# Startup loads of the token weights and first patch tile, their waits on the tensor engine, and the filler matmul counts

A Trainium2 kernel in raw Bass, reviewed for correctness before it was run.

## The reference

~~~python
import numpy as np
import jax
import jax.numpy as jnp
def _softmax(x, axis=-1):
    return jax.nn.softmax(x, axis=axis)
def _gelu(x):
    return jax.nn.gelu(x, approximate=True)
def _silu(x):
    return jax.nn.silu(x)
def _sigmoid(x):
    return jax.nn.sigmoid(x)
def _layernorm(x, axis=-1, eps=1e-05):
    m = jnp.mean(x, axis=axis, keepdims=True)
    v = jnp.var(x, axis=axis, keepdims=True)
    return (x - m) / jnp.sqrt(v + eps)
def _scatter_add(tgt, idx, src, axis=0):
    return tgt.at[idx].add(src)
def _segment_sum(src, seg, n):
    return jax.ops.segment_sum(src, seg, n)
kernel_name = 'mk_vit_tower_d1_tok_img768_r4_a71a41'
def setup_inputs(seed: int=0):
    np.random.seed(seed)
    _w = jnp.asarray
    def _rec_inputs():
        import jax
        import jax.numpy as jnp
        _rk = jax.random.key(seed)
        x = -0.00016672 + 0.999947 * jax.random.normal(jax.random.fold_in(_rk, 1), (32, 3, 96, 96), jnp.float32)
        return x
    x = _rec_inputs()
    def _L0_tok_setup():
        import jax, jax.numpy as jnp
        import numpy as np
        PH = PW = 16
        key = jax.random.key(seed)
        k1, k2, k3 = jax.random.split(key, 3)
        B, C, H, W_ = (64, 3, 96, 96)
        embed_dim = 192
        patch_dim = C * PH * PW
        x = jax.random.normal(k1, (B, C, H, W_), dtype=jnp.float32)
        W = jax.random.normal(k2, (embed_dim, patch_dim), dtype=jnp.float32) * 0.02
        b = jax.random.normal(k3, (embed_dim,), dtype=jnp.float32) * 0.02
        return {'x': x, 'W': W, 'b': b}
    _L0_tok_all = _L0_tok_setup()
    _L0_tok_in = {k: v for k, v in _L0_tok_all.items() if k in ('W', 'b')}
    del _L0_tok_all
    def _L0_attn_setup():
        import jax, jax.numpy as jnp
        import numpy as np
        EPS = 1e-05
        B, T, C = (8, 512, 192)
        H = 4 * C
        LAYER_ID, N_LAYER = (4, 12)
        def _ln(x, w, b):
            mu = x.mean(-1, keepdims=True)
            var = ((x - mu) ** 2).mean(-1, keepdims=True)
            return (x - mu) / jnp.sqrt(var + EPS) * w + b
        def _wkv_scan(w, k, v):
            a0 = jnp.zeros(k.shape[1:], k.dtype)
            b0 = jnp.zeros_like(a0)
            m0 = jnp.full_like(a0, -1e+38)
            def step(carry, kv):
                a, b, m = carry
                kt, vt = kv
                mm = jnp.maximum(m + w, kt)
                e1 = jnp.exp(m + w - mm)
                e2 = jnp.exp(kt - mm)
                return ((e1 * a + e2 * vt, e1 * b + e2, mm), (a, b, m))
            _, (A, Bd, M) = jax.lax.scan(step, (a0, b0, m0), (k, v))
            return (A, Bd, M)
        def bi_wkv(w, u, k, v):
            kt = jnp.swapaxes(k, 0, 1)
            vt = jnp.swapaxes(v, 0, 1)
            af, bf, mf = _wkv_scan(w, kt, vt)
            ab, bb, mb = _wkv_scan(w, kt[::-1], vt[::-1])
            ab, bb, mb = (ab[::-1], bb[::-1], mb[::-1])
            kk = kt + u
            M = jnp.maximum(jnp.maximum(mf, mb), kk)
            ef = jnp.exp(mf - M)
            eb = jnp.exp(mb - M)
            ec = jnp.exp(kk - M)
            y = (ef * af + eb * ab + ec * vt) / (ef * bf + eb * bb + ec)
            return jnp.swapaxes(y, 0, 1)
        key = jax.random.key(seed)
        ks = jax.random.split(key, 9)
        x = jax.random.normal(ks[0], (B, T, C), jnp.float32)
        r01 = LAYER_ID / (N_LAYER - 1)
        h = np.arange(C, dtype=np.float64)
        decay = (-5.0 + 8.0 * (h / (C - 1)) ** (0.7 + 1.3 * r01)).astype(np.float32)
        zigzag = ((np.arange(C) + 1) % 3 - 1).astype(np.float32) * 0.5
        first = (np.float32(np.log(0.3)) + zigzag).astype(np.float32)
        s = 0.02
        return {'x': x, 'ln1_w': jnp.ones((C,), jnp.float32), 'ln1_b': jnp.zeros((C,), jnp.float32), 'ln2_w': jnp.ones((C,), jnp.float32), 'ln2_b': jnp.zeros((C,), jnp.float32), 'decay': jnp.asarray(decay), 'first': jnp.asarray(first), 'Wk_a': s * jax.random.normal(ks[1], (C, C), jnp.float32), 'Wv_a': s * jax.random.normal(ks[2], (C, C), jnp.float32), 'Wr_a': s * jax.random.normal(ks[3], (C, C), jnp.float32), 'Wo_a': s * jax.random.normal(ks[4], (C, C), jnp.float32), 'Wk_f': s * jax.random.normal(ks[5], (H, C), jnp.float32), 'Wv_f': s * jax.random.normal(ks[6], (C, H), jnp.float32), 'Wr_f': s * jax.random.normal(ks[7], (C, C), jnp.float32)}
    _L0_attn_all = _L0_attn_setup()
    _L0_attn_in = {k: v for k, v in _L0_attn_all.items() if k in ('ln1_w', 'ln1_b', 'ln2_w', 'ln2_b', 'decay', 'first', 'Wk_a', 'Wv_a', 'Wr_a', 'Wo_a', 'Wk_f', 'Wv_f', 'Wr_f')}
    del _L0_attn_all
    def _L0_ffn_setup():
        import jax, jax.numpy as jnp
        import numpy as np
        B, N, D, H, E, HID, TOPK = (8, 197, 192, 12, 8, 768, 2)
        def _layernorm(x, w, b, eps=1e-05):
            mu = jnp.mean(x, axis=-1, keepdims=True)
            var = jnp.mean((x - mu) ** 2, axis=-1, keepdims=True)
            return (x - mu) * jax.lax.rsqrt(var + eps) * w + b
        key = jax.random.key(seed)
        ks = jax.random.split(key, 8)
        s = 0.02
        return {'x': jax.random.normal(ks[0], (B, N, D), jnp.float32), 'norm1_w': jnp.ones((D,), jnp.float32), 'norm1_b': jnp.zeros((D,), jnp.float32), 'qkv_w': jax.random.normal(ks[1], (3 * D, D), jnp.float32) * s, 'qkv_b': jnp.zeros((3 * D,), jnp.float32), 'proj_w': jax.random.normal(ks[2], (D, D), jnp.float32) * s, 'proj_b': jnp.zeros((D,), jnp.float32), 'norm2_w': jnp.ones((D,), jnp.float32), 'norm2_b': jnp.zeros((D,), jnp.float32), 'w_gate': jax.random.normal(ks[3], (D, E), jnp.float32) * s, 'W1': jax.random.normal(ks[4], (E, D, HID), jnp.float32) * s, 'b1': jnp.zeros((E, HID), jnp.float32), 'W2': jax.random.normal(ks[5], (E, HID, D), jnp.float32) * s, 'b2': jnp.zeros((E, D), jnp.float32)}
    _L0_ffn_all = _L0_ffn_setup()
    _L0_ffn_in = {k: v for k, v in _L0_ffn_all.items() if k in ('norm1_w', 'norm1_b', 'qkv_w', 'qkv_b', 'proj_w', 'proj_b', 'norm2_w', 'norm2_b', 'w_gate', 'W1', 'b1', 'W2', 'b2')}
    del _L0_ffn_all
    return {'x': x, 'L0_tok_W': _L0_tok_in['W'], 'L0_tok_b': _L0_tok_in['b'], 'L0_attn_ln1_w': _L0_attn_in['ln1_w'], 'L0_attn_ln1_b': _L0_attn_in['ln1_b'], 'L0_attn_ln2_w': _L0_attn_in['ln2_w'], 'L0_attn_ln2_b': _L0_attn_in['ln2_b'], 'L0_attn_decay': _L0_attn_in['decay'], 'L0_attn_first': _L0_attn_in['first'], 'L0_attn_Wk_a': _L0_attn_in['Wk_a'], 'L0_attn_Wv_a': _L0_attn_in['Wv_a'], 'L0_attn_Wr_a': _L0_attn_in['Wr_a'], 'L0_attn_Wo_a': _L0_attn_in['Wo_a'], 'L0_attn_Wk_f': _L0_attn_in['Wk_f'], 'L0_attn_Wv_f': _L0_attn_in['Wv_f'], 'L0_attn_Wr_f': _L0_attn_in['Wr_f'], 'L0_ffn_norm1_w': _L0_ffn_in['norm1_w'], 'L0_ffn_norm1_b': _L0_ffn_in['norm1_b'], 'L0_ffn_qkv_w': _L0_ffn_in['qkv_w'], 'L0_ffn_qkv_b': _L0_ffn_in['qkv_b'], 'L0_ffn_proj_w': _L0_ffn_in['proj_w'], 'L0_ffn_proj_b': _L0_ffn_in['proj_b'], 'L0_ffn_norm2_w': _L0_ffn_in['norm2_w'], 'L0_ffn_norm2_b': _L0_ffn_in['norm2_b'], 'L0_ffn_w_gate': _L0_ffn_in['w_gate'], 'L0_ffn_W1': _L0_ffn_in['W1'], 'L0_ffn_b1': _L0_ffn_in['b1'], 'L0_ffn_W2': _L0_ffn_in['W2'], 'L0_ffn_b2': _L0_ffn_in['b2']}
def reference(x, L0_tok_W, L0_tok_b, L0_attn_ln1_w, L0_attn_ln1_b, L0_attn_ln2_w, L0_attn_ln2_b, L0_attn_decay, L0_attn_first, L0_attn_Wk_a, L0_attn_Wv_a, L0_attn_Wr_a, L0_attn_Wo_a, L0_attn_Wk_f, L0_attn_Wv_f, L0_attn_Wr_f, L0_ffn_norm1_w, L0_ffn_norm1_b, L0_ffn_qkv_w, L0_ffn_qkv_b, L0_ffn_proj_w, L0_ffn_proj_b, L0_ffn_norm2_w, L0_ffn_norm2_b, L0_ffn_w_gate, L0_ffn_W1, L0_ffn_b1, L0_ffn_W2, L0_ffn_b2):
    import jax
    import jax.numpy as jnp
    def _L0_tok_ref(x, W, b):
        import jax, jax.numpy as jnp
        import numpy as np
        PH = PW = 16
        B, C, H, Wd = x.shape
        Hp, Wp = (H // PH, Wd // PW)
        patches = x.reshape(B, C, Hp, PH, Wp, PW)
        patches = patches.transpose(0, 2, 4, 1, 3, 5).reshape(B, Hp * Wp, C * PH * PW)
        return jnp.einsum('bnp,ep->bne', patches, W) + b
    def _L0_attn_ref(x, ln1_w, ln1_b, ln2_w, ln2_b, decay, first, Wk_a, Wv_a, Wr_a, Wo_a, Wk_f, Wv_f, Wr_f):
        import jax, jax.numpy as jnp
        import numpy as np
        EPS = 1e-05
        B, T, C = (8, 512, 192)
        H = 4 * C
        LAYER_ID, N_LAYER = (4, 12)
        def _ln(x, w, b):
            mu = x.mean(-1, keepdims=True)
            var = ((x - mu) ** 2).mean(-1, keepdims=True)
            return (x - mu) / jnp.sqrt(var + EPS) * w + b
        def _wkv_scan(w, k, v):
            a0 = jnp.zeros(k.shape[1:], k.dtype)
            b0 = jnp.zeros_like(a0)
            m0 = jnp.full_like(a0, -1e+38)
            def step(carry, kv):
                a, b, m = carry
                kt, vt = kv
                mm = jnp.maximum(m + w, kt)
                e1 = jnp.exp(m + w - mm)
                e2 = jnp.exp(kt - mm)
                return ((e1 * a + e2 * vt, e1 * b + e2, mm), (a, b, m))
            _, (A, Bd, M) = jax.lax.scan(step, (a0, b0, m0), (k, v))
            return (A, Bd, M)
        def bi_wkv(w, u, k, v):
            kt = jnp.swapaxes(k, 0, 1)
            vt = jnp.swapaxes(v, 0, 1)
            af, bf, mf = _wkv_scan(w, kt, vt)
            ab, bb, mb = _wkv_scan(w, kt[::-1], vt[::-1])
            ab, bb, mb = (ab[::-1], bb[::-1], mb[::-1])
            kk = kt + u
            M = jnp.maximum(jnp.maximum(mf, mb), kk)
            ef = jnp.exp(mf - M)
            eb = jnp.exp(mb - M)
            ec = jnp.exp(kk - M)
            y = (ef * af + eb * ab + ec * vt) / (ef * bf + eb * bb + ec)
            return jnp.swapaxes(y, 0, 1)
        Bn, Tn, Cn = x.shape
        h = _ln(x, ln1_w, ln1_b)
        k = h @ Wk_a.T
        v = h @ Wv_a.T
        sr = jax.nn.sigmoid(h @ Wr_a.T)
        y = bi_wkv(decay / Tn, first / Tn, k, v)
        x = x + sr * y @ Wo_a.T
        h = _ln(x, ln2_w, ln2_b)
        kf = jnp.square(jax.nn.relu(h @ Wk_f.T))
        x = x + jax.nn.sigmoid(h @ Wr_f.T) * (kf @ Wv_f.T)
        return x
    def _L0_ffn_ref(x, norm1_w, norm1_b, qkv_w, qkv_b, proj_w, proj_b, norm2_w, norm2_b, w_gate, W1, b1, W2, b2):
        import jax, jax.numpy as jnp
        import numpy as np
        B, N, D, H, E, HID, TOPK = (8, 197, 192, 12, 8, 768, 2)
        def _layernorm(x, w, b, eps=1e-05):
            mu = jnp.mean(x, axis=-1, keepdims=True)
            var = jnp.mean((x - mu) ** 2, axis=-1, keepdims=True)
            return (x - mu) * jax.lax.rsqrt(var + eps) * w + b
        Bx, Nx, C = x.shape
        hd = C // H
        scale = hd ** (-0.5)
        xn = _layernorm(x, norm1_w, norm1_b)
        qkv = (xn @ qkv_w.T + qkv_b).reshape(Bx, Nx, 3, H, hd).transpose(2, 0, 3, 1, 4)
        q, k, v = (qkv[0], qkv[1], qkv[2])
        attn = jax.nn.softmax(jnp.einsum('bhqd,bhkd->bhqk', q, k) * scale, axis=-1)
        o = jnp.einsum('bhqk,bhkd->bqhd', attn, v).reshape(Bx, Nx, C)
        x = x + (o @ proj_w.T + proj_b)
        xn2 = _layernorm(x, norm2_w, norm2_b).reshape(-1, C)
        T = xn2.shape[0]
        logits = xn2 @ w_gate
        top_vals, top_idx = jax.lax.top_k(logits, TOPK)
        gates = jax.nn.softmax(top_vals, axis=-1)
        gates_full = jnp.zeros((T, E), xn2.dtype).at[jnp.arange(T)[:, None], top_idx].add(gates)
        def body(acc, p):
            w1, bb1, w2, bb2, g = p
            h = jax.nn.gelu(xn2 @ w1 + bb1, approximate=False)
            return (acc + g[:, None] * (h @ w2 + bb2), None)
        moe_out, _ = jax.lax.scan(body, jnp.zeros_like(xn2), (W1, b1, W2, b2, gates_full.T))
        return x + moe_out.reshape(Bx, Nx, C)
    h = _L0_tok_ref(x, L0_tok_W, L0_tok_b)
    h = h + _L0_attn_ref(_layernorm(h, axis=-1), L0_attn_ln1_w, L0_attn_ln1_b, L0_attn_ln2_w, L0_attn_ln2_b, L0_attn_decay, L0_attn_first, L0_attn_Wk_a, L0_attn_Wv_a, L0_attn_Wr_a, L0_attn_Wo_a, L0_attn_Wk_f, L0_attn_Wv_f, L0_attn_Wr_f)
    h = h + _L0_ffn_ref(_layernorm(h, axis=-1), L0_ffn_norm1_w, L0_ffn_norm1_b, L0_ffn_qkv_w, L0_ffn_qkv_b, L0_ffn_proj_w, L0_ffn_proj_b, L0_ffn_norm2_w, L0_ffn_norm2_b, L0_ffn_w_gate, L0_ffn_W1, L0_ffn_b1, L0_ffn_W2, L0_ffn_b2)
    return h
_drawn_inputs = setup_inputs
def setup_inputs(seed=0):
    import zlib
    import numpy as np
    out = dict(_drawn_inputs(seed))
    spreads = {'L0_attn_ln1_w': (1.0, 0.6),
     'L0_attn_ln1_b': (0.0, 0.8),
     'L0_attn_ln2_w': (1.0, 0.6),
     'L0_attn_ln2_b': (0.0, 0.8),
     'L0_ffn_norm1_w': (1.0, 0.6),
     'L0_ffn_norm1_b': (0.0, 0.8),
     'L0_ffn_qkv_b': (0.0, 0.631),
     'L0_ffn_proj_b': (0.0, 0.581),
     'L0_ffn_norm2_w': (1.0, 0.6),
     'L0_ffn_norm2_b': (0.0, 2.0),
     'L0_ffn_b1': (0.0, 2.0),
     'L0_ffn_b2': (0.0, 0.815)}
    factors = {'L0_attn_decay': 8.0,
     'L0_attn_first': 31.191,
     'L0_attn_Wk_a': 8.0,
     'L0_attn_Wv_a': 8.0,
     'L0_attn_Wr_a': 8.0,
     'L0_attn_Wo_a': 8.0,
     'L0_attn_Wk_f': 3.219,
     'L0_attn_Wv_f': 2.953,
     'L0_attn_Wr_f': 8.0,
     'L0_ffn_qkv_w': 7.914,
     'L0_ffn_proj_w': 3.899,
     'L0_ffn_W1': 3.608}
    for name, (base, spread) in spreads.items():
        noise = np.random.default_rng([zlib.crc32(name.encode()), seed]).standard_normal(out[name].shape)
        drawn = base * np.exp(spread * noise) if base else spread * noise
        out[name] = jnp.asarray(drawn.astype(out[name].dtype))
    for name, factor in factors.items():
        out[name] = (out[name] * factor).astype(out[name].dtype)
    return out
~~~

## The kernel before

This version passed the check below.

Parts that the change does not touch are left out, as marked.

~~~python
from contextlib import ExitStack
import concourse.bass as bass
from concourse import mybir
F32 = mybir.dt.float32
I32 = mybir.dt.int32
U32 = mybir.dt.uint32
ALU = mybir.AluOpType
ACT = mybir.ActivationFunctionType
AX = mybir.AxisListType
B, NT, C = 32, 36, 192
TOK = B * NT
PD = 768
KP = PD // 128
G = 4
GI = B // G
GT = GI * NT
T = 128
TILES = TOK // T
C1 = C - 128
HID = 768
HB = HID // 128
NH, HD = 12, 16
HS = 3
NS = NH // HS
HW = HD + 1
SW = HS * HW
NR = C // 32
E = 8
MT = (2 * TOK + E * 127) // 128
FULL = 2 * TOK // 128
XW = 256 + E
EPS = 1e-5
FAR = -1e38
SPLIT = (0, 2, 4, 6, TILES)
BATCH = {"a": (0, 3, 5, 7, TILES), "2": SPLIT, "b": SPLIT, "g": SPLIT}
BT = 3
# ... lines 37 to 44 left out
def cuts(t, n):
    marks = sorted({T * t, T * t + T} | {x for x in range(0, TOK, n) if T * t < x < T * t + T})
    out = []
    for lo, hi in zip(marks, marks[1:]):
        a, b = lo - T * t, hi - T * t
        if a == 32 and b > 64:
            out += [(lo // n, 32, 64), (lo // n, 64, b)]
        else:
            out.append((lo // n, a, b))
    return out
WHOLE = 1.5 * 2.0 ** 30
WHOLE64 = 1.5 * 2.0 ** 29
CI = 16
IC = CI + CI // 2
PITCH = NT + 1
WL = IC * PITCH + 1
WS = WL + 1
WN = IC * NT
CONST = [("ident", 128), ("iota", 128), ("before", T), ("ones", T), ("head0", 8), ("head1", 4),
         ("slab", C), ("slot", MT + 1), ("token", TILES), ("spare", 1), ("keep", E * TILES),
         ("tile", TILES), ("power", 6)]
CHAN = ["ln1_w", "ln1_b", "ln2_w", "ln2_b", "n1_w", "n1_b", "n2_w", "n2_b", "decay", "first",
        "q_b", "k_b", "v_b"]
def offsets(parts):
    at, out = 0, {}
    for name, n in parts:
        out[name] = (at, n)
        at += n
    return out, at
CAT, CN = offsets(CONST)
VAT = {name: 2 * i for i, name in enumerate(CHAN)}
ORDER = """
tok:0 tok:1 tok:2 stats:a:0 apply:a:0 tok:3 tok:4 tok:5 turn:a:0 kvr:0:0 stats:a:1 apply:a:1 turn:a:1 kvr:0:1 wkv:0:0
wkv:0:1 kvr:1:0 wkv:0:2 kvr:1:1 sub:0:0 wexp:0:0 wexp:0:1 sub:0:1 wexp:0:2 wexp:0:3 wexp:0:4 wkv:0:3 tok:6 wkv:0:4
tok:7 tok:8 stats:a:2 stats:a:3 apply:a:2 apply:a:3 turn:a:2 turn:a:3 kvr:2:0 kvr:2:1 wexp:0:5 wkv:0:5 sum:0:0 wkv:0:6
sum:0:1 rc:0 wkv:0:7 kvr:0:2 kvr:0:3 wkv:1:0 wkv:1:1 wo:0 hx:0 wo:1 kvr:1:3 hx:1 sub:1:0 wexp:1:0 wexp:1:1 wkv:1:2
stats:2:0 kvr:1:2 sub:1:1 wkv:1:3 wexp:1:2 wexp:1:3 wexp:1:4 apply:2:0 turn:2:0 wkv:1:4 stats:2:1 kf:0:0 apply:2:1
kf:1:0 kf:2:0 kvr:2:2 kvr:2:3 wexp:1:5 wkv:1:5 sum:1:0 wkv:1:6 sum:1:1 rc:1 wkv:1:7 rv:0 rv:1 turn:2:1 wo:2 hx:2 ff:0
wo:3 hx:3 stats:2:2 stats:2:3 apply:2:2 apply:2:3 kf:0:1 kf:1:1 kf:2:1 turn:2:2 turn:2:3 stats:b:0 apply:b:0 turn:b:0
rv:2 rv:3 ff:1 kf:0:2 kf:1:2 kf:2:2 vt:0 stats:b:1 apply:b:1 turn:b:1 rv:4 qk:0 rv:5 spread:0:0 spread:1:0 kf:0:3
kf:1:3 kf:2:3 ff:2 stats:b:2 apply:b:2 turn:b:2 vl:0:0 vm:0:0 sc:0:0 sc:1:0 s:0 s:1 exp:0 exp:1 s:2 exp:2 s:3 s:4 s:5
exp:3 exp:4 rv:6 rv:7 exp:5 rv:8 ff:3 vt:1 pt:0 pt:1 vl:1:0 stats:b:3 qk:1 spread:1:1 spread:0:1 vt:2 apply:b:3
turn:b:3 pv:0 pv:1 pt:2 pt:3 ot:0 sc:0:1 s:6 sc:1:1 s:7 s:8 s:9 s:10 exp:6 exp:7 vm:1:0 qk:2 spread:1:2 s:11
spread:0:2 ot:1 pv:2 pv:3 vl:0:1 vl:1:1 exp:8 exp:9 exp:10 exp:11 vt:3 ot:2 sc:0:2 s:12 vm:0:1 vm:1:1 s:13 s:14 exp:12
exp:13 sc:1:2 s:15 s:16 s:17 pt:4 pt:5 qk:3 spread:0:3 ot:3 spread:1:3 pv:4 pv:5 pt:6 proj:0 stats:g:0 pt:7 ot:4 pv:6
ot:5 pv:7 vl:0:2 vl:1:2 apply:g:0 sc:0:3 s:18 exp:14 exp:15 exp:16 exp:17 s:19 s:20 s:21 vm:0:2 pt:8 pt:9 ot:6 ot:7
pv:8 exp:18 exp:19 exp:20 pv:9 proj:1 vm:1:2 exp:21 turn:g:0 sc:1:3 s:22 pt:10 stats:g:1 s:23 exp:22 vl:0:3 pt:11 ot:8
ot:9 exp:23 pv:10 pv:11 vl:1:3 logits:0 vm:0:3 ot:10 pt:12 apply:g:1 pt:13 base:0 proj:2 stats:g:2 ot:11 turn:g:1
vm:1:3 pv:12 pv:13 pt:14 pt:15 ot:12 ot:13 apply:g:2 pv:14 pv:15 turn:g:2 ot:14 ot:15 proj:3 stats:g:3 logits:1
logits:2 apply:g:3 base:1 base:2 base:3 turn:g:3 logits:3
"""
def schedule():
    return [tuple(int(x) if x.isdigit() and not (i == 1 and s[:5] in ("stats", "apply") or s[:4] == "turn" and i == 1) else x
                  for i, x in enumerate(s.split(":"))) for s in ORDER.split()]
FILL = "kvr:0:0=4 kvr:0:1=3 logits:2=3 turn:g:3=5 logits:3=3 rank=6 list=14 xt:0=5"
def fillers():
    return {s.split("=")[0]: int(s.split("=")[1]) for s in FILL.split()}
WKV_PARTS = 8
WARM = 4
TWICE = "2b"
ON_ACT = "a2 a3 20 21 22 23"
TOK_BY_ACT = range(5, TILES)
def kvr_blocks(w):
    return range(1) if w == 1 else range(2)
def kf_blocks(part):
    return range(2 * part, 2 * part + 2)
def jobs_of(step):
    kind, x = step[0], step[-1]
    if kind in ("tok", "rv"):
        return [(kind, x)]
    if kind == "turn":
        return [("turn", step[1], x, b) for b in range(2)]
    if kind == "sub":
        return [("sub", step[1], x, i) for i in range(3)]
    if kind == "sum":
        return [("sum", step[1], x, i) for i in range(3)]
    if kind == "kvr":
        return [("kvr", x, step[1], b) for b in kvr_blocks(step[1])]
    if kind == "wo":
        return [("wo", t) for t in tiles_of("2", x)]
    if kind == "kf":
        return [("kf", x, m) for m in kf_blocks(step[1])]
    if kind == "qk":
        return [("q", x), ("k", x), ("qk1", x)]
    if kind == "vt":
# ... lines 130 to 134 left out
    if kind == "proj":
        return [("proj", t) for t in tiles_of("g", x)]
    if kind == "logits":
        return [("lg", x)]
    return []
def moe_jobs():
    out = [("b1",), ("rank",), ("list",)]
    out += [("xt", 0), ("xt", 1), ("h", 0, 0), ("h", 0, 1)]
    for j in range(MT):
        if j + 1 < MT:
            out += [("h", j + 1, 0), ("h", j + 1, 1)]
        if j + 2 < MT:
            out.append(("xt", j + 2))
        out.append(("y", j))
    return out
def build(nc, xp, chan, const, tokw, tokb, kvrw, wow, kfw, rfw, vfw, qkvw, projw, projb, gatew,
          w1a, w1b, w2, b2, out):
    STEPS = schedule()
    JOBS = [j for s in STEPS for j in jobs_of(s)] + moe_jobs()
    NBANK = 8
    PLACE = {j: (n % NBANK, n // NBANK) for n, j in enumerate(JOBS)}
    LNS = [s[1:] for s in STEPS if s[0] == "stats"]
    APPLIED = [s[1:] for s in STEPS if s[0] == "apply"]
    BY_ACT = [s for s in APPLIED if f"{s[0]}{s[1]}" in ON_ACT.split()]
    BY_DVE = [s for s in APPLIED if s not in BY_ACT]
    TURNED = [s[1:] for s in STEPS if s[0] == "turn"]
    assert LNS and len(set(JOBS)) == len(JOBS)
    ctx = ExitStack()
    with ctx:
        def sb(name, shape, dt=F32):
            return ctx.enter_context(nc.sbuf_tensor(name, shape, dt))
        def sem(name):
            return ctx.enter_context(nc.semaphore(name))
        ARENA = 2 * E * HID + E * HB * C
# ... lines 169 to 174 left out
        K, KU, V, ER = ([carve(WS) for _ in range(2)] for _ in range(4))
        W, MF, MB, E1F, E1B, E2F, E2B, EVF, EVB = (carve(WS) for _ in range(9))
        P3 = carve(3 * WN)
        Z = [carve(WN) for _ in range(2)]
        TOKW = carve(KP * C)
        WOWODD = carve(C)
# ... lines 181 to 184 left out
        W2 = arena[:, 2 * E * HID:ARENA].rearrange("p (e n) -> p e n", e=E)
        patch = sb("patch", [128, G * KP * GT])
        XP = patch[:, :].rearrange("p (n k t) -> p n k t", n=TILES, k=KP)
        KW = GI * 2 * NT
        SG = GI // 2 * NH * NT
        HALFP = 2 * KW + SG
        KE = [patch[:, HALFP * i:HALFP * i + 2 * KW].rearrange("p (b n) -> p b n", b=2) for i in range(2)]
        SS = [patch[:, HALFP * i + 2 * KW:HALFP * (i + 1)].rearrange("p (q n) -> p q n", q=GI // 2) for i in range(2)]
        ffn = sb("ffn", [128, HB * BT * T + BT * C + 2 * HID])
        KF = ffn[:, 0:HB * BT * T].rearrange("p (m t) -> p m t", m=HB)
        TH = ffn[:, HB * BT * T:HB * BT * T + BT * C].rearrange("p (t c) -> p t c", t=BT)
        KFW = ffn[:, HB * BT * T + BT * C:].rearrange("p (b n) -> p b n", b=2)
        KVRW = sb("kvrw", [128, 2, 3 * C])
        WOW = sb("wow", [128, 2, C])
        rvw = sb("rvw", [128, 2 * HID])
        RFW = rvw[:, 0:2 * C].rearrange("p (b n) -> p b n", b=2)
        VFW = rvw[:, 2 * C:2 * C + HB * C].rearrange("p (m n) -> p m n", m=HB)
        QKVW = sb("qkvw", [128, 2, 3 * C])
        PROJW = sb("projw", [128, 2, C])
        OT0 = KVRW[:, :, :].rearrange("p b n -> p (b n)")
        MINUS = sb("minus", [128, 128])
        GATEW = sb("gatew", [128, 2, E])
        CH = sb("chans", [128, 2 * len(CHAN)])
        WU = sb("wu", [128, 6])
        KB = sb("kb", [128, NH + 1])
        PAR = KB[:, 4:6]
        CO = sb("consts", [128, CN])
        TOKB = sb("tokb_s", [T, C])
        H = sb("h", [T, TILES, C])
        X = sb("x", [T, TILES, C])
        XH = sb("xh", [T, 2 * BT, C])
        HT = sb("ht", [128, 2, TOK])
        ST = sb("st", [T, TILES, 6])
        MV = sb("mv", [T, TILES, 2])
        VA = sb("va", [T, 2, TILES])
        RS = sb("rs", [T, 2, TILES])
        NB = {k: sb("nb_" + k, [T, 2, TILES]) for k in "a2bg"}
        SHIFT = sb("shift", [T, TILES])
        QT = sb("qt", [128, 2, 2, GT + 32])
        KT = sb("kt", [128, 2, GT])
        VT = sb("vt", [T, BT, NH, HW])
        vs_ = sb("vs", [128, GI * NS * SW])
        VS = vs_[0:HS * NT, :].rearrange("p (i c) -> p i c", i=GI)
        MX = sb("mx", [128, 2, GI])
        RI = sb("ri", [128, 2, NH])
        PT = sb("pt", [108, 2, 512])
        O = sb("o", [128, 2, C])
        OT1 = sb("ot1", [128, TOK])
        OT = (OT0, OT1)
        LG = sb("lg", [T, TILES, E])
        TOP = sb("top", [T, TILES, E])
        TIX = sb("tix", [T, TILES, E], U32)
        banks = ctx.enter_context(nc.psum_tensor("banks", [128, NBANK, 512], F32))
        names = ["chan", "const", "tokw", "tokb", "kvrw", "wow", "kfw", "rfw", "vfw", "qkvw", "projw",
                 "gatew", "b2", "w1a", "w1b", "b1", "w2"]
        loaded = {n: sem("loaded_" + n) for n in names}
        patch_loaded = [sem(f"patch_loaded{t}") for t in range(TILES)]
        bank_full = [sem(f"bank_full{b}") for b in range(NBANK)]
        bank_free = [sem(f"bank_free{b}") for b in range(NBANK)]
# ... lines 244 to 306 left out
        def turned_(eng, kind, g):
            for b in range(2):
                taken(eng, ("turn", kind, g, b))
        def normalised(eng, step):
            if step in BY_ACT:
# ... lines 312 to 314 left out
        def xh_free(eng, kind, g):
            k = APPLIED.index((kind, g))
            earlier = [i for i in range(k) if APPLIED[i][1] % 2 == g % 2]
            if earlier:
                kk, gg = APPLIED[earlier[-1]]
                full(eng, ("turn", kk, gg, 1))
                if kk == "g":
                    eng.wait_ge(xh_stored[gg], 32)
# ... lines 323 to 349 left out
        def rcarve(n):
            rat[0] += n
            assert rat[0] <= G * KP * GT
            return patch[0:T, rat[0] - n:rat[0]]
        NC2 = 2 * TILES
        NACT = 8
        NDVE = (NC2 - NACT + 1) // 2
        ONEB = rcarve(NC2 * 64).rearrange("p (i b) -> p i b", b=64)
        RT, AA = (rcarve(NC2 * 2 * MT).rearrange("p (i a) -> p i a", a=2 * MT) for _ in range(2))
# ... lines 359 to 364 left out
        MK, TMP = (qcarve(2 * TILES * E)[0:T].rearrange("p (c e t) -> p c e t", c=2, e=E) for _ in range(2))
        M12, CUM, EXC, SF = (qcarve(TILES * E)[0:T] for _ in range(4))
        IXF, DD, TE, END, BASE, SL, AQ, BB = (qcarve(NC2)[0:T] for _ in range(8))
        TG = qcarve(NC2, "k")[0:T]
        HALF = qcarve(2 * MT, "k")[0:T]
        EJC = qcarve(MT * E, "k")[0:T].rearrange("p (j e) -> p j e", e=E)
        EJ = qcarve(MT, "k")[0:T]
        GF = rcarve(TILES * E).rearrange("p (t e) -> p t e", e=E)
        G1, G2 = (qcarve(TILES * E, "k")[0:T].rearrange("p (e t) -> p e t", e=E) for _ in range(2))
        assert MT <= 32 and 128 * 9 >= TOK
        fat = [0]
        def fcarve(n):
            fat[0] += n
            assert fat[0] <= ffn.shape[1]
            return ffn[:, fat[0] - n:fat[0]]
        XG = [vs_[:, XW * i:XW * (i + 1)] for i in range(3)]
        YG = [fcarve(C) for _ in range(2)]
        XT = [fcarve(256).rearrange("p (b t) -> p b t", b=2) for _ in range(2)]
        LST = fcarve(2 * MT)
        LT2 = fcarve(2 * MT).rearrange("p (a j) -> p a j", a=2)
        IG, IS, EJI = (fcarve(MT).bitcast(I32) for _ in range(3))
        USED = fcarve(1).bitcast(I32)
        HST = [fcarve(HID) for _ in range(2)]
        GB = OT0[:, 0:C]
        WE = [rvw[:, 0:HID + HID // 2 + HB], fcarve(HID + HID // 2 + HB)]
        v_dram = nc.dram_tensor("v_scratch", [TOK, NH * HW], F32).ap()
        xh_dram = nc.dram_tensor("xh_scratch", [TOK, XW], F32).ap()
        block = ctx.enter_context(nc.Block())
        @block.sync
        def _(sp):
            def load(name, dst, src):
                sp.dma_start(dst, src).then_inc(loaded[name], 16)
            load("tokw", TOKW, tokw)
            for t in range(TILES):
                sp.dma_start(XP[:, t], xp[t]).then_inc(patch_loaded[t], 16)
                if t == 0:
                    load("tokb", TOKB[:, :], tokb)
                    load("chan", CH[:, :], chan)
                if t == 1:
                    load("const", CO[:, :], const)
                if t == 3:
                    for b in range(2):
                        thirds = kvrw[:, b, :].rearrange("p (w c) -> p w c", w=3)
                        load("kvrw", KVRW[:, b, 0:3 * 128].rearrange("p (w c) -> p w c", w=3), thirds[:, :, 0:128])
                        load("kvrw", KVRW[:, b, 3 * 128:].rearrange("p (w c) -> p w c", w=3), thirds[:, :, 128:C])
            load("wow", WOW[:, 0, :], wow[:, 0, :])
            load("wow", WOW[0:C1, 1, :], wow[0:C1, 1, :])
            load("wow", WOWODD[C1:128, :], wow[C1:128, 1, :])
            load("kfw", KFW, kfw)
            load("rfw", RFW[:, 0, :], rfw[:, 0, :])
            load("rfw", RFW[0:C1, 1, :], rfw[0:C1, 1, :])
            load("vfw", VFW, vfw)
            for b in range(2):
                rows = 128 if b == 0 else C1
                thirds = qkvw[0:rows, b, :].rearrange("p (w c) -> p w c", w=3)
                load("qkvw", QKVW[0:rows, b, 0:256].rearrange("p (w c) -> p w c", w=2), thirds[:, 0:2, 0:128])
                load("qkvw", QKVW[0:rows, b, 256:384].rearrange("p (w c) -> p w c", w=2), thirds[:, 0:2, 128:C])
                load("qkvw", QKVW[0:rows, b, 384:], thirds[:, 2, :])
            load("qkvw", QKVW[C1:128, 1, 128:256], qkvw[C1:128, 1, C:C + 128])
            load("projw", PROJW[:, 0, :], projw[:, 0, :])
            load("projw", PROJW[0:C1, 1, :], projw[0:C1, 1, :])
            load("projw", PROJW[C1:C1 + 1, 1, :], projb[0:1, :])
            load("projw", PROJW[C1 + 1:128, 1, :], projw[C1 + 1:128, 1, :])
            load("gatew", GATEW[:, 0, :], gatew[:, 0, :])
            load("gatew", GATEW[0:C1, 1, :], gatew[0:C1, 1, :])
            wo_seen = n_experts = 0
            def experts(upto):
                nonlocal n_experts
                for e in range(n_experts, upto):
                    load("w1a", W1A[:, e, :], w1a[:, e, :])
                    for r in range(2):
                        load("w1b", W1B[C1 * r:C1 * (r + 1), e, :], w1b[0:C1, e, HID // 2 * r:HID // 2 * (r + 1)])
                    load("w2", W2[:, e, :], w2[:, e, :])
                if n_experts < E and upto == E:
                    load("b1", B1ROWS, w1b[C1, :, :].rearrange("e (m p) -> (e m) p", p=128))
                n_experts = upto
            for step in STEPS:
                kind, g = step[0], step[-1]
                if kind == "apply" and step[1] == "g":
                    normalised(sp, step[1:])
                    tiles = tiles_of("g", g)
                    rows = xh_dram[T * tiles[0]:T * tiles[-1] + T, :].rearrange("(t p) c -> p t c", p=T)
                    xh = XH[:, BT * (g % 2):BT * (g % 2) + len(tiles), :]
                    sp.dma_start(rows[:, :, 0:C], xh).then_inc(xh_stored[g], 16)
                    sp.dma_start(rows[:, :, C:256], xh[:, :, 128:C]).then_inc(xh_stored[g], 16)
                if kind == "vt":
                    sp.wait_ge(ones_set, 1)
                    tiles = tiles_of("b", g)
                    for t in tiles:
                        taken(sp, ("vt", t))
                    sp.dma_start(v_dram[T * tiles[0]:T * tiles[-1] + T, :].rearrange("(t p) c -> p t c", p=T),
                                 VT[:, 0:len(tiles), :, :].rearrange("p t h x -> p t (h x)")).then_inc(v_stored[g], 16)
                if kind == "vl":
                    half = step[1]
                    lo = GT * g + GT // 2 * half
                    for part in batches("b", lo, lo + GT // 2):
                        sp.wait_ge(v_stored[part], 16)
                    if g:
                        full(sp, ("pv", GI // 2 * (g - 1) + 2 * half + 1))
                    images = slice(4 * half, 4 * half + 4)
                    src = v_dram[GT * g:GT * (g + 1), :].rearrange("(i t) c -> t i c", t=NT)[:, images, :]
                    for h in range(HS):
                        sp.dma_start(VS[NT * h:NT * (h + 1), images, :], src).then_inc(v_loaded[2 * g + half], 16)
                    if half == 1:
                        experts(min(E, 4 + 2 * (g + 1)))
                if kind == "wo":
                    wo_seen += 1
                    if wo_seen == G:
                        full(sp, ("wo", TILES - 1))
                        full(sp, ("wo", TILES // 2))
                        experts(4)
                if kind == "pt" and g == 3 * (GI // 2) + 1:
                    full(sp, step)
                    load("b2", B2, b2[0:E, :].partition_broadcast(128))
            sp.wait_ge(gates_ready, 1)
            sp.dma_start(xh_dram[:, 256:XW].rearrange("(t p) e -> p t e", p=T), GF).then_inc(gates_stored, 16)
            sp.wait_ge(h_done, TILES)
            sp.dma_start(out[0:TOK, :].rearrange("(t p) c -> p t c", p=T), H[:, :, :]).then_inc(base_stored, 16)
            sp.wait_ge(index_ready, 1)
            sp.dma_start(out[TOK:TOK + 128, :], O[:, 0, :]).then_inc(base_stored, 16)
            sp.wait_ge(base_stored, 32)
            n_used = used(sp)
            def landed(a):
                if a >= MT:
                    sp.wait_ge(scattered, 16 * MT)
                    return
                with sp.If(n_used > a):
                    landed(a + 2)
                with sp.Else():
                    sp.wait_ge(scattered, 16 * a)
            landed(FULL)
        @block.gpsimd
        def _(pool):
# ... lines 498 to 519 left out
            pool.memset(VT[:, :, :, HD:HW], 1.0).then_inc(ones_set, 1)
            pool.wait_ge(loaded["const"], 16)
            pool.tensor_scalar(MINUS[:, :], const_("ident"), -1.0, 0.0, ALU.mult, ALU.add).then_inc(minus_ready, 1)
            nstat = 0
# ... lines 524 to 545 left out
            def gather(j):
                if j >= 3:
                    full(pool, ("xt", j - 3))
                    pool.wait_ge(gate_taken, j - 2)
                pool.indirect_dma_start(XG[j % 3], None, xh_dram[:, :],
# ... lines 551 to 585 left out
        def _(act):
            ch = Chain(act, act_step)
            A = act.activation
            act.wait_ge(loaded["chan"], 16)
            A(KB[:, NH:NH + 1], CH[:, 0:1], ACT.Tanh)
            act.wait_ge(cleared, 1)
            affine = {"a": ("ln1_w", "ln1_b"), "2": ("ln2_w", "ln2_b"), "b": ("n1_w", "n1_b"), "g": ("n2_w", "n2_b")}
            for step in STEPS:
                kind, g = step[0], step[-1]
                if kind == "apply" and step[1:] in BY_ACT:
                    act.wait_ge(nb_ready, APPLIED.index(step[1:]) + 1)
                    xh_free(act, step[1], g)
# ... lines 598 to 605 left out
                    ins.then_inc(xh_scaled, 1)
                if kind == "tok" and g in TOK_BY_ACT:
                    ps = full(act, step)
                    freed(A(H[:, g, :], ps[0:T, 0:C], ACT.Identity), step)
                if kind == "turn":
                    w, b_ = affine[step[1]]
                    tiles = tiles_of(step[1], g)
# ... lines 613 to 813 left out
        def _(dve):
            ch = Chain(dve, dve_step)
            TTR, TS, STT, CP, RED = dve.tensor_tensor, dve.tensor_scalar, dve.scalar_tensor_tensor, dve.tensor_copy, dve.tensor_reduce
            dve.memset(O[:, :, :], 0.0).then_inc(warm_ready, 1)
            dve.wait_ge(loaded["chan"], 16)
            dve.wait_ge(cleared, 1)
            ch.step(TS(WU[:, 0:4], CH[:, VAT["decay"]:VAT["decay"] + 4], 1.0 / NT, None, ALU.mult))
# ... lines 821 to 824 left out
            dve.sem_inc(wu_ready, 1)
            dve.wait_ge(loaded["const"], 16)
            ch.step(RED(PAR, const_("head0").rearrange("p (h e) -> p e h", e=2), AX.X, ALU.add))
            for b in range(2):
                TS(KB[:, 2 * b:2 * b + 2], PAR, CH[:, VAT["k_b"] + b:VAT["k_b"] + b + 1], None, ALU.mult).then_inc(kb_ready, 1)
            half = HALF.rearrange("p (a j) -> p a j", a=2)
            for a in range(2):
                ch.then(TS(half[:, a, :], const_("slot", T)[:, 0:MT], 64.0 * a, None, ALU.add))
            dve.wait_ge(loaded["tokb"], 16)
            def tok(t):
                ps = full(dve, ("tok", t))
# ... lines 836 to 962 left out
            def score(n):
                gg, r = divmod(n, NR)
                ps = full(dve, ("s", n))[:, 0:GI * NT].rearrange("p (h k) -> p h k", h=GI)
                ch.step(RED(MX[:, n % 2, :], ps, AX.X, ALU.max))
                if r == 0 and gg >= 2:
                    full(dve, ("pt", GI // 2 * (gg - 1) - 1))
                e = SS[gg % 2][:, :, 2 * NT * r:2 * NT * (r + 1)].rearrange("p q (h k) -> p q h k", h=2)
# ... lines 970 to 984 left out
            def base(g):
                sl = slice_of("g", g)
                ch.step(TTR(SHIFT[:, sl], NB["a"][:, 0, sl], NB["b"][:, 0, sl], ALU.add))
                for t in tiles_of("g", g):
                    STT(H[:, t, :], H[:, t, :], SHIFT[:, t:t + 1], X[:, t, :], ALU.add, ALU.add).then_inc(h_done, 1)
            def logits(g):
                tiles = tiles_of("g", g)
                ps = full(dve, ("lg", g))[0:T, 0:len(tiles) * E].rearrange("p (t e) -> p t e", e=E)
# ... lines 993 to 1000 left out
            for step in STEPS:
                kind, x = step[0], step[-1]
                if kind == "tok" and x not in TOK_BY_ACT:
                    tok(x)
                elif kind == "stats":
# ... lines 1006 to 1024 left out
                elif kind == "proj":
                    proj(x)
                elif kind == "logits":
                    logits(x)
            def te(x):
                return x.rearrange("p (t e) -> p t e", e=E)
# ... lines 1031 to 1043 left out
            taken(dve, ("b1",))
            ps = full(dve, ("rank",))
            ch.step(TS(TE[:, 0:E], ps[0:T, T:T + E], 63.5, WHOLE, ALU.add, ALU.add))
            ch.step(TS(TE[:, 0:E], TE[:, 0:E], WHOLE, None, ALU.subtract))
            ch.step(dve.tensor_tensor_scan(END[:, 0:E], const_("ones", T)[:, 0:E], TE[:, 0:E], 0.0, ALU.mult, ALU.add))
            ch.step(TTR(BASE[:, 0:E], END[:, 0:E], TE[:, 0:E], ALU.subtract))
            et = lambda x: x.rearrange("p (e t) -> p e t", e=E)
            freed(TTR(et(SF), et(ps[0:T, 0:TILES * E]), bc(BASE[:, 0:E].unsqueeze(2), [T, E, TILES]), ALU.add), ("rank",))
            taken(dve, ("rank",))
            ch.step(TTR(TMP, MK, bc(et(SF).unsqueeze(1), [T, 2, E, TILES]), ALU.mult))
            ch.step(RED(SL.rearrange("p (c t) -> p c t", c=2), TMP.rearrange("p c e t -> p c t e"), AX.X, ALU.add))
# ... lines 1055 to 1082 left out
            ch.then(dve.memset(O[:, 0, :], 0.0))
            ps = full(dve, ("list",))
            TS(IG[:, :], ps[:, 0:MT], -1.0, 0.0, ALU.add, ALU.max).then_inc(list_ready, 1)
            freed(CP(LST[:, 0:MT], ps[:, 0:MT]), ("list",))
            taken(dve, ("list",))
            ch.step(TS(LT2[:, 1, :], LST[:, 0:MT], 0.0, const_("spare"), ALU.is_equal, ALU.mult))
            ch.step(STT(IS[:, :], LST[:, 0:MT], -1.0, LT2[:, 1, :], ALU.add, ALU.add))
            dve.sem_inc(index_ready, 1)
            full(dve, ("rv", TILES - 1))
            dve.wait_ge(loaded["w1a"], 16 * E)
            dve.wait_ge(loaded["w1b"], 32 * E)
            weights(0)
            weights(1)
# ... lines 1096 to 1099 left out
            for j in range(2):
                take_gate(j)
            dve.wait_ge(loaded["b2"], 16)
            def gated(j):
                if j + 2 < MT:
# ... lines 1105 to 1112 left out
                ps = full(dve, ("y", j))
                freed(STT(YG[j % 2], ps[:, 0:C], LST[:, MT + j:MT + j + 1], GB, ALU.mult, ALU.add), ("y", j))
            for j in range(FULL):
                if j + 2 <= FULL:
                    take_gate(j + 2)
                gated(j)
            n_used = used(dve)
            def rest(a):
                if a < MT:
                    with dve.If(n_used > a):
                        for j in pair(a):
                            if j + 1 < MT:
                                take_gate(j + 1)
                            gated(j)
                        rest(a + 2)
            rest(FULL)
        @block.tensor
        def _(pe):
            ident = const_("ident")
            mm = pe.matmul
            def begin(job):
                b, n = PLACE[job]
                if n:
                    pe.wait_ge(bank_free[b], n)
                return banks[:, b, :]
            def end(ins, job):
                ins.then_inc(bank_full[PLACE[job][0]], 1)
            pe.wait_ge(warm_ready, 1)
            for _ in range(WARM):
                mm(banks[:, NBANK - 1, 0:2 * C], O[:, 0, 0:128], O[:, :, :].rearrange("p b c -> p (b c)"), start=True, stop=True)
            pe.wait_ge(loaded["tokw"], 16)
            tw = TOKW.rearrange("p (k c) -> p k c", k=KP)
            def over_channels(dst, moving, stationary):
                mm(dst, stationary[0], moving[0], start=True, stop=False)
                return mm(dst, stationary[1], moving[1], start=False, stop=True)
            def side_by_side(dst, moving, stationary, jobs):
                for ps, st in zip(dst, stationary):
                    mm(ps, st[0], moving[0], start=True, stop=False)
                for i, (ps, st, job) in enumerate(zip(dst, stationary, jobs)):
                    r = slice(C1 * i, C1 * (i + 1))
                    end(mm(ps, st[1][r], moving[1][r], start=False, stop=True), job)
            def w_(wt, lo, hi):
                return wt[:, 0, lo:hi], wt[:, 1, lo:hi]
            def h_(lo, hi):
                return HT[:, 0, lo:hi], HT[:, 1, lo:hi]
            filler = fillers()
            def keep_busy(ps, *step):
                for _ in range(filler.get(":".join(str(x) for x in step), 0)):
                    mm(ps[:, 0:C], ident, CO[:, 0:C], start=True, stop=True)
            seen = set()
            def need(*ns):
                for n in ns:
                    if n not in seen:
                        pe.wait_ge(loaded[n], 16 * {"kvrw": 4, "wow": 3, "qkvw": 7, "projw": 4, "rfw": 2, "gatew": 2}.get(n, 1))
                        seen.add(n)
            for step in STEPS:
                kind, g = step[0], step[-1]
                if kind == "tok":
                    pe.wait_ge(patch_loaded[g], 16)
                    ps = begin(("tok", g))
                    for k in range(KP):
                        ins = mm(ps[0:T, 0:C], XP[:, g, k, :], tw[:, k, :], start=(k == 0), stop=(k == KP - 1 and g not in TOK_BY_ACT))
                    if g in TOK_BY_ACT:
                        need("const", "tokb")
                        ins = mm(ps[0:T, 0:C], const_("ones", 1), TOKB[0:1, :], start=False, stop=True)
                    end(ins, ("tok", g))
                elif kind == "turn":
                    need("const")
                    for b in range(2):
                        job = ("turn", step[1], g, b)
                        ps = begin(job)
                        if b == 0:
                            keep_busy(ps, *step)
                            normalised(pe, step[1:])
                        rows = 128 if b == 0 else C1
                        for i in range(len(tiles_of(step[1], g))):
                            ins = pe.transpose(ps[0:rows, T * i:T * (i + 1)], XH[:, BT * (g % 2) + i, 128 * b:128 * b + rows], ident[0:T, 0:T])
                        end(ins, job)
                elif kind == "kvr":
                    if "kvrw" not in seen:
                        pe.wait_ge(weights_cleared, 1)
                    need("kvrw")
                    for w in step[1:2]:
                        for b in kvr_blocks(w):
                            ps = begin(("kvr", g, w, b))
                            if b == 0:
                                keep_busy(ps, *step)
                                for part in batches("a", GT * g, GT * (g + 1)):
                                    turned_(pe, "a", part)
                            at = 128 * w if b == 0 else 3 * 128 + C1 * (w // 2)
                            end(over_channels(ps[:, 0:GT], h_(GT * g, GT * (g + 1)), w_(KVRW, at, at + 128)), ("kvr", g, w, b))
                elif kind == "sub":
                    c, w = step[1:]
# ... lines 1206 to 1319 left out
                elif kind == "proj":
                    need("projw")
                    for i, t in enumerate(tiles_of("g", g)):
# ... lines 1323 to 1327 left out
                        end(over_channels(ps[0:T, 0:C], w_(PROJW, 0, C), [o[:, T * t:T * (t + 1)] for o in OT]), ("proj", t))
                elif kind == "logits":
                    need("gatew")
                    ps = begin(("lg", g))
# ... lines 1332 to 1335 left out
                    end(ins, ("lg", g))
            pe.wait_ge(loaded["b1"], 16)
            ps = begin(("b1",))
            end(pe.transpose(ps[:, 0:E * HB], B1ROWS, ident[0:E * HB, 0:E * HB]), ("b1",))
            ps = begin(("rank",))
            keep_busy(ps, "rank")
            pe.wait_ge(mask_ready, 1)
            mm(ps[0:T, 0:TILES * E], const_("before", T), M12[:, :], start=True, stop=False)
            pe.wait_ge(mask_ready, 2)
            mm(ps[0:T, 0:TILES * E], const_("ones", T), EXC[:, :], start=False, stop=True)
            end(mm(ps[0:T, T:T + E], const_("ones", T), CUM.rearrange("p (e t) -> p e t", e=E)[:, :, TILES - 1], start=True, stop=True), ("rank",))
            ps = begin(("list",))
            keep_busy(ps, "list")
            for i in range(NC2):
                if i == 0:
# ... lines 1351 to 1357 left out
                for a in range(2):
                    ins = mm(ps[64 * a:64 * a + 64, 0:MT], ONEB[:, i, :], RT[:, i, MT * a:MT * (a + 1)], start=(i == 0), stop=(i == NC2 - 1))
            end(ins, ("list",))
            for n, k in (("w1a", 1), ("w1b", 2), ("w2", 1)):
                pe.wait_ge(loaded[n], 16 * k * E)
            def tile_expert(j):
                return pe.value_load(EJI[0:1, j:j + 1], min_val=0, max_val=E - 1)
            def turn_tokens(j):
                ps = begin(("xt", j))
                keep_busy(ps, "xt", j)
                pe.wait_ge(gathered[j % 3], 16 * (j // 3 + 1))
                pe.transpose(ps[:, 0:128], XG[j % 3][:, 0:128], ident)
                end(pe.transpose(ps[:, 128:256], XG[j % 3][:, 128:256], ident), ("xt", j))
            def up(j):
                taken(pe, ("xt", j))
                if j == 0:
                    pe.wait_ge(index_ready, 1)
                pe.wait_ge(we_ready, j + 1)
                we, xt = WE[j % 2], XT[j % 2]
                ps = [begin(("h", j, i)) for i in range(2)]
                for m in range(HB):
                    mm(ps[m // 3][:, 128 * (m % 3):128 * (m % 3 + 1)], we[:, 128 * m:128 * (m + 1)], xt[:, 0, :], start=(m % 3 == 0), stop=False)
                for k in range(3):
                    for i in range(2):
                        r = slice(C1 * i, C1 * (i + 1))
                        ins = mm(ps[i][:, 128 * k:128 * (k + 1)], we[r, HID + 128 * k:HID + 128 * (k + 1)], xt[r, 1, :], start=False, stop=(k == 2))
                        if k == 2:
                            end(ins, ("h", j, i))
# ... lines 1386 to 1422 left out
EXPS = ("e2f", "e1f", "e2b", "e1b", "p", "r")
# ... lines 1424 to 1427 left out
def kernel(**inputs):
# ... lines 1429 to 1452 left out
    arrays = {
# ... lines 1454 to 1461 left out
        "b2": np.tile(a["L0_ffn_b2"], (TILES, 1)),
# ... lines 1463 to 1465 left out
    for name, v in arrays.items():
        data["in_" + name] = np.ascontiguousarray(v)
        args[name] = nc.dram_tensor("in_" + name, v.shape, F32, kind="ExternalInput").ap()
    args["out"] = nc.dram_tensor("out_0", (TOK + 128, C), F32, kind="ExternalOutput").ap()
# ... lines 1470 to 1473 left out
~~~

## The change

The change shortens the start of the kernel by splitting the token-embedding weights and the first patch tile into three pieces of two contraction blocks each, issued alternately. The first `tok` job then begins its matmuls as soon as the blocks it needs have arrived, with a staged wait before every second block. Later `tok` jobs keep their per-tile waits. More filler matmuls before the first two expert token transposes keep the tensor engine busy while the gathers arrive.

~~~diff
--- before.py
+++ after.py
@@ -95,9 +95,9 @@
 """
 def schedule():
     return [tuple(int(x) if x.isdigit() and not (i == 1 and s[:5] in ("stats", "apply") or s[:4] == "turn" and i == 1) else x
                   for i, x in enumerate(s.split(":"))) for s in ORDER.split()]
-FILL = "kvr:0:0=4 kvr:0:1=3 logits:2=3 turn:g:3=5 logits:3=3 rank=6 list=14 xt:0=5"
+FILL = "kvr:0:0=4 kvr:0:1=3 logits:2=3 turn:g:3=5 logits:3=3 rank=6 list=14 xt:0=11 xt:1=3"
 def fillers():
     return {s.split("=")[0]: int(s.split("=")[1]) for s in FILL.split()}
 WKV_PARTS = 8
 WARM = 4
@@ -393,11 +393,14 @@
         @block.sync
         def _(sp):
             def load(name, dst, src):
                 sp.dma_start(dst, src).then_inc(loaded[name], 16)
-            load("tokw", TOKW, tokw)
+            for k in range(0, KP, 2):
+                load("tokw", TOKW[:, C * k:C * (k + 2)], tokw[:, C * k:C * (k + 2)])
+                sp.dma_start(XP[:, 0, k:k + 2, :], xp[0, :, k:k + 2, :]).then_inc(patch_loaded[0], 16)
             for t in range(TILES):
-                sp.dma_start(XP[:, t], xp[t]).then_inc(patch_loaded[t], 16)
+                if t:
+                    sp.dma_start(XP[:, t], xp[t]).then_inc(patch_loaded[t], 16)
                 if t == 0:
                     load("tokb", TOKB[:, :], tokb)
                     load("chan", CH[:, :], chan)
                 if t == 1:
@@ -1139,9 +1142,8 @@
                 ins.then_inc(bank_full[PLACE[job][0]], 1)
             pe.wait_ge(warm_ready, 1)
             for _ in range(WARM):
                 mm(banks[:, NBANK - 1, 0:2 * C], O[:, 0, 0:128], O[:, :, :].rearrange("p b c -> p (b c)"), start=True, stop=True)
-            pe.wait_ge(loaded["tokw"], 16)
             tw = TOKW.rearrange("p (k c) -> p k c", k=KP)
             def over_channels(dst, moving, stationary):
                 mm(dst, stationary[0], moving[0], start=True, stop=False)
                 return mm(dst, stationary[1], moving[1], start=False, stop=True)
@@ -1167,11 +1169,15 @@
                         seen.add(n)
             for step in STEPS:
                 kind, g = step[0], step[-1]
                 if kind == "tok":
-                    pe.wait_ge(patch_loaded[g], 16)
+                    if g:
+                        pe.wait_ge(patch_loaded[g], 16)
                     ps = begin(("tok", g))
                     for k in range(KP):
+                        if g == 0 and k % 2 == 0:
+                            pe.wait_ge(loaded["tokw"], 8 * k + 16)
+                            pe.wait_ge(patch_loaded[0], 8 * k + 16)
                         ins = mm(ps[0:T, 0:C], XP[:, g, k, :], tw[:, k, :], start=(k == 0), stop=(k == KP - 1 and g not in TOK_BY_ACT))
                     if g in TOK_BY_ACT:
                         need("const", "tokb")
                         ins = mm(ps[0:T, 0:C], const_("ones", 1), TOKB[0:1, :], start=False, stop=True)
~~~

## The check

The check is the build for the chip, then a run in the instruction-level simulator with its race detector on. The run must end, and the outputs must be finite and agree with the reference within bounds. The ways it can end:

A. it passes
B. a data race: two accesses to the same memory (SBUF, PSUM or DRAM) that nothing orders, a PSUM bank conflict among them
C. a semaphore race: a wait that different increments can meet, or an increment or clear that is not ordered with a wait and can change what the wait sees
D. deadlock or hang: instructions wait on each other for ever, whether the build finds the cycle, the simulator stops, or the run times out
E. NaN or inf turns up in an output or on the way
F. wrong values: finite, but they differ from the reference by more than the check allows
G. a read of memory that was never written or still holds another tile's data, or an access out of bounds
H. the build refuses the kernel: no space, an operand or instruction that the hardware rules do not allow, or a check of the builder such as low-precision accumulation
I. the chip stops the program with an error

## The review, before the run

**Counts.** `KP` is 6, so `for k in range(0, KP, 2)` issues three `tokw` pieces and three pieces of patch tile 0. Each of `loaded["tokw"]` and `patch_loaded[0]` ends at 48. The tensor engine waits for `8 * k + 16`, which is 16, 32 and 48 at k = 0, 2 and 4. All three totals are reachable, so nothing hangs. The loop over t skips tile 0 with `if t:`, so that tile is not loaded twice.

**What the partial waits prove.** This place deserves the least trust. SP issues all six DMAs back to back with no wait between them. Three DMAs in flight therefore share `loaded["tokw"]`, and three share `patch_loaded[0]`.

The wait for 16 is meant to say that piece 0 has landed. The Trainium skill page "DMA: Bandwidth & Descriptors" says that a DMA's 16 is the sum of increments from engines that finish independently. It adds that a wait can pass early when a later DMA on the same semaphore supplies part of the count.

With 128 partitions, each piece uses 16 DMA engines. Suppose engine 15 is slow and the other 15 have finished pieces 0 and 1. The count is then 30, so the wait for 16 passes although engine 15's partitions of piece 0 are stale. With all three pieces done on 15 engines the count is 45, and the wait for 32 passes too. Only 48, the full sum, is unambiguous.

Issuing from one SP queue does not close this, since completion is not FIFO per issuing engine. The matmul `mm(ps[0:T, 0:C], XP[:, g, k, :], tw[:, k, :], ...)` at k = 0..3 therefore rests on waits that different increments can meet.

**Comparison with the visible older code.** `kvrw` has four loads and waits for 64, `wow` waits for 48, and `qkvw` waits for 112. `xh_stored` and `base_stored` wait for 32, their full sums. Patch tiles have one semaphore each, `v_loaded` one per half group, and `gathered` one per slot. None of these takes an intermediate count while a sibling DMA is in flight. The new waits are the first visible ones that do.

**Numerics if the waits happen to pass in order.** The pieces cover blocks 0–1, 2–3 and 4–5 of both operands. `start=(k == 0)` and `stop` at k = 5 are unchanged for tile 0, which is outside `TOK_BY_ACT`. The values would match the version before.

**Later tiles.** The global wait on `tokw` is gone. `tok:0` is first in `ORDER` and reaches 48 on both semaphores, so `tok:1` onward follows complete weights in the tensor engine's program order. Later reuse of `TOKW` in the arena still follows `full(sp, ("wo", ...))`.

**Shapes.** `XP[:, 0, k:k+2, :]` is [128, 2, 128], and `xp[0, :, k:k+2, :]` agrees if `xp[t]` has the three dimensions of `XP[:, t]`. `TOKW` is a flat carve, so `tokw[:, C * k:C * (k + 2)]` fits if the DRAM tensor is also flat, as the old whole load suggests. Both array definitions are out of sight, which leaves a small build risk.

**Fillers.** `xt:0=11` and `xt:1=3` reach `keep_busy(ps, "xt", j)` after `begin(("xt", j))`, so the bank is already owned. They write columns 0–191 with `start=True`, and the two transposes overwrite columns 0–255 before `end`. No semaphore count changes, and their inputs `ident` and `CO` were loaded long before.

**Warm-up.** The `WARM` matmuls use the last bank and zeros in `O`; `tok:0` uses bank 0. There is no conflict.

**Closing judgement.** The full-count waits, bank reuse and arithmetic hold. Nothing orders piece 1's increments after piece 0's. A race detector that treats DMA completions as unordered should reject the wait for 16. It passes only if the detector treats one queue as FIFO.

Chances: A 25%, B 5%, C 64%, D 1%, E 1%, F 1%, G 1%, H 2%, I 0%.

Forecast: C

## The result

The version failed with a semaphore race.

~~~text
SemaphoreRace: PE (I-4392) waits for semaphore $102 loaded_tokw >= 16, which can be met by SP (I-52) (incremented it to 16) and also by SP (I-56) (incremented it to 48): on hardware the wait may pass after either.
~~~

## The repair

A later version passed the same check. Against the failing version:

~~~diff
--- before.py
+++ after.py
@@ -229,22 +229,23 @@
         RI = sb("ri", [128, 2, NH])
         PT = sb("pt", [108, 2, 512])
         O = sb("o", [128, 2, C])
         OT1 = sb("ot1", [128, TOK])
         OT = (OT0, OT1)
         LG = sb("lg", [T, TILES, E])
         TOP = sb("top", [T, TILES, E])
         TIX = sb("tix", [T, TILES, E], U32)
         banks = ctx.enter_context(nc.psum_tensor("banks", [128, NBANK, 512], F32))
-        names = ["chan", "const", "tokw", "tokb", "kvrw", "wow", "kfw", "rfw", "vfw", "qkvw", "projw",
+        names = ["chan", "const", "tokb", "kvrw", "wow", "kfw", "rfw", "vfw", "qkvw", "projw",
                  "gatew", "b2", "w1a", "w1b", "b1", "w2"]
         loaded = {n: sem("loaded_" + n) for n in names}
         patch_loaded = [sem(f"patch_loaded{t}") for t in range(TILES)]
+        first_loaded = [sem(f"first_loaded{i}") for i in range(KP // 2)]
         bank_full = [sem(f"bank_full{b}") for b in range(NBANK)]
         bank_free = [sem(f"bank_free{b}") for b in range(NBANK)]
         cleared = sem("cleared")
         weights_cleared = sem("weights_cleared")
         dve_step = sem("dve_step")
         act_step = sem("act_step")
         pool_step = sem("pool_step")
         wu_ready = sem("wu_ready")
         var_ready = sem("var_ready")
@@ -389,20 +390,20 @@
         WE = [rvw[:, 0:HID + HID // 2 + HB], fcarve(HID + HID // 2 + HB)]
         v_dram = nc.dram_tensor("v_scratch", [TOK, NH * HW], F32).ap()
         xh_dram = nc.dram_tensor("xh_scratch", [TOK, XW], F32).ap()
         block = ctx.enter_context(nc.Block())
         @block.sync
         def _(sp):
             def load(name, dst, src):
                 sp.dma_start(dst, src).then_inc(loaded[name], 16)
             for k in range(0, KP, 2):
-                load("tokw", TOKW[:, C * k:C * (k + 2)], tokw[:, C * k:C * (k + 2)])
-                sp.dma_start(XP[:, 0, k:k + 2, :], xp[0, :, k:k + 2, :]).then_inc(patch_loaded[0], 16)
+                sp.dma_start(TOKW[:, C * k:C * (k + 2)], tokw[:, C * k:C * (k + 2)]).then_inc(first_loaded[k // 2], 16)
+                sp.dma_start(XP[:, 0, k:k + 2, :], xp[0, :, k:k + 2, :]).then_inc(first_loaded[k // 2], 16)
             for t in range(TILES):
                 if t:
                     sp.dma_start(XP[:, t], xp[t]).then_inc(patch_loaded[t], 16)
                 if t == 0:
                     load("tokb", TOKB[:, :], tokb)
                     load("chan", CH[:, :], chan)
                 if t == 1:
                     load("const", CO[:, :], const)
                 if t == 3:
@@ -1169,20 +1170,19 @@
                         seen.add(n)
             for step in STEPS:
                 kind, g = step[0], step[-1]
                 if kind == "tok":
                     if g:
                         pe.wait_ge(patch_loaded[g], 16)
                     ps = begin(("tok", g))
                     for k in range(KP):
                         if g == 0 and k % 2 == 0:
-                            pe.wait_ge(loaded["tokw"], 8 * k + 16)
-                            pe.wait_ge(patch_loaded[0], 8 * k + 16)
+                            pe.wait_ge(first_loaded[k // 2], 32)
                         ins = mm(ps[0:T, 0:C], XP[:, g, k, :], tw[:, k, :], start=(k == 0), stop=(k == KP - 1 and g not in TOK_BY_ACT))
                     if g in TOK_BY_ACT:
                         need("const", "tokb")
                         ins = mm(ps[0:T, 0:C], const_("ones", 1), TOKB[0:1, :], start=False, stop=True)
                     end(ins, ("tok", g))
                 elif kind == "turn":
                     need("const")
                     for b in range(2):
                         job = ("turn", step[1], g, b)
~~~

## Which parts matter

Each of these was run through the same check:

- only the part of the repair at lines 242 to 242 (from `bank_full = [sem(f"bank_full{b}") for b in range(NBANK)]`) of the failing version: failed with a semaphore race, as before
- the repair without its part at lines 238 to 238 (from `names = ["chan", "const", "tokw", "tokb", "kvrw", "wow", "kfw", "rfw",`) of the failing version: passed the check

## Why

**The fault.** It is in the new staged load and its waits. SP issues three `tokw` pieces in the loop, all through the same semaphore:

`load("tokw", TOKW[:, C * k:C * (k + 2)], tokw[:, C * k:C * (k + 2)])`

The pieces of patch tile 0 go out between them, each on `patch_loaded[0]`. SP waits for nothing among the six DMAs, so all can be in flight together. The tensor engine waits for running totals:

`pe.wait_ge(loaded["tokw"], 8 * k + 16)`

At k = 0, 2 and 4 this asks for 16, 32 and 48. The final total is 16 × 3 = 48, so only the last wait needs every increment. The first is meant to say "piece 0 has landed", yet any 16 of the 48 increments meet it.

**The message.** The tool names the wait `loaded_tokw >= 16` and two SP increments that can meet it. I-52 takes the semaphore to 16 and I-56 takes it to 48. The numbers fit the loop: `tokw` and patch DMAs alternate, so the first and third `tokw` pieces stand four instructions apart. Nothing orders the third piece's increment after the tensor engine's first wait, so the wait may pass after either. The report stops at this pair. It does not say why the second piece is not the one named.

The waits on `patch_loaded[0]` have the same form, with three DMAs and waits for 16, 32 and 48. No run shows them reported by themselves.

**The repair.** It makes three semaphores, `first_loaded[0]` to `first_loaded[2]`. Each counts one pair only, a `tokw` piece and the matching patch piece:

`.then_inc(first_loaded[k // 2], 16)`

The tensor engine then waits once per pair:

`pe.wait_ge(first_loaded[k // 2], 32)`

Two DMAs of 16 make 32, so the wait asks for the full sum. It cannot pass until both pieces have posted everything, and no other DMA touches that semaphore. This cures the fault. It does not merely quiet the check, because the count now identifies the data. The staging is kept, since the matmuls at k = 0 and 1 can still start before the later pieces have landed.

**Which parts count.** Adding only the part at line 242, the `first_loaded` list, failed as before. The list is needed by name, but declaring it changes no wait. The repair without the edit of `names`, which only drops the now unused `loaded["tokw"]`, passed. That edit is tidying.

The cure therefore lies in the SP increments and the tensor engine's wait, which depend on each other and on the list. These were not run apart.

The new `FILL` counts remain in the repaired version, which passed, so they have no part in the failure. The split into three pieces and the dropped global `tokw` wait remain too, so neither is a fault by itself; the split became one through the shared semaphore and the partial waits.

**Not settled.** No run shows wrong numbers from this version. Giving only `tokw` its own semaphores and leaving `patch_loaded[0]` shared is not run; by the same arithmetic it would leave the second set of ambiguous waits.

## On a chip

By the Trainium skill page "DMA: Bandwidth & Descriptors", it can do harm: two DMAs in flight on one semaphore can let a wait pass before the first has fully landed, and stale partitions were observed that way on trn2 in another program. Here the first `tok:0` matmuls could read partitions of `TOKW` or `XP` that have not arrived and give a wrong first token tile. How often this kernel would meet that timing is not shown.

## The review in hindsight

The review was right, and the step that decided it was asking what a partial count proves and not only whether it can be reached. It noted that "SP issues all six DMAs back to back with no wait between them". It then worked out that 15 finished engines on two pieces already give 30, enough for the wait for 16.

It also set the new waits against the older visible ones, which ask for full sums such as 64, 48 and 112. That marked the staged waits as a new pattern in the visible code.

It closed on a condition, that the version passes only if the detector treats one queue as FIFO. The check rejected the version, and the tool reports the third `tokw` piece's SP increment as able to meet the first wait; it does not state how it models the queue. The clearance of the fillers holds too, since they stand unchanged in the version that passed.

## What to carry to other kernels

When one load is cut into pieces so that a consumer can start early, check whether the pieces still share a semaphore. While the pieces are in flight together, a wait for part of the total does not say which piece has landed, even when all were issued in order from one queue. Give each stage its own semaphore and wait for the full sum of the DMAs that count on it. Where several DMAs in flight together share a semaphore, check that the wait asks for all of them, as the repaired wait for 32 does, and that no other DMA in flight counts on it unless something orders its increment after that wait or after the increments that the wait counts.
